# A change to a kernel

A Trainium2 kernel in raw Bass. Each change is traced through the code before it is run; then its result is given, and at the end why.

## The inputs

From the reference program:

~~~python
kernel_name = 'mk_xattn_ffn_d1_seqx_r4_30f332'
~~~

The reference program's inputs, by name, type and shape:

~~~text
x: float32 [8, 100, 256]
ctx_1024: float32 [8, 361, 256]
L0_xattn_Wq: float32 [256, 256]
L0_xattn_bq: float32 [256]
L0_xattn_Wk: float32 [256, 256]
L0_xattn_bk: float32 [256]
L0_xattn_Wv: float32 [256, 256]
L0_xattn_bv: float32 [256]
L0_xattn_Wo: float32 [256, 256]
L0_xattn_bo: float32 [256]
L0_ffn_router_w: float32 [256, 8]
L0_ffn_expert_bias: float32 [8]
L0_ffn_w1: float32 [8, 256, 256]
L0_ffn_w2: float32 [8, 256, 256]
L0_ffn_w3: float32 [8, 256, 256]
L0_ffn_sw1: float32 [256, 256]
L0_ffn_sw2: float32 [256, 256]
L0_ffn_sw3: float32 [256, 256]
~~~

## The kernel

This version passes the check below. Parts that the changes do not touch are left out, as marked.

~~~python
from contextlib import ExitStack
from typing import Any, NamedTuple
import numpy as np
import concourse.bass as bass
from concourse import mybir
F32 = mybir.dt.float32
F32R = mybir.dt.float32r
BF16 = mybir.dt.bfloat16
I32 = mybir.dt.int32
U32 = mybir.dt.uint32
ACT = mybir.ActivationFunctionType
ALU = mybir.AluOpType
AX_X = mybir.AxisListType.X
P = 128
BANK = 512
EPS = 1e-5
PARTS = 3
RUNS = [(0, 3, 0), (1, 3, 48), (2, 1, 99)]
# ... lines 19 to 28 left out
def at(n):
    return Step(n // 2, n % 2)
# ... lines 31 to 34 left out
def wait_count(eng, sem, count):
    if isinstance(count, int) and count <= 0:
        return
    eng.wait_ge(sem, count)
def xattn_ffn(nc, x, ctx_in, wq, bq, wk, bk, wv, bv, wo, bo, router_w, expert_bias,
              w1, w2, w3, sw1, sw2, sw3, out):
    B, SQ, D = x.shape
    SK = ctx_in.shape[1]
    H = 16
    HD = D // H
    E, _, F = w1.shape
    KC = D // P
    FC = F // P
    TC = (SK + P - 1) // P
# ... lines 49 to 51 left out
    HG = 4
    G = H // HG
    GQ = HG * SQ
    COPIES = sum(k for _, k, _ in RUNS)
    ROWS = COPIES * HD + PARTS
    ONES = 96
    NT = B * SQ
    HALF = NT // 2
    HB = B // 2
    HM = H // KC
    SCALE = HD ** -0.5
    S_BANKS = TC
    TOPK = 2
# ... lines 65 to 67 left out
    UP = KC * 2 * F
# ... lines 69 to 72 left out
    with ExitStack() as ctx:
        def place(offset, name, shape, dt=F32):
            return nc.alloc_sbuf_tensor_at(name, shape, dt, offset=offset)
# ... lines 76 to 85 left out
        def sem(name):
            return ctx.enter_context(nc.semaphore(name))
# ... lines 88 to 95 left out
        xnT = place(early, "xnT", [P, KC, NT])
        qf = place(early + 4 * KC * NT, "qf", [P, KC, NT])
        qr = place(early + 8 * KC * NT, "qr", [P, KC, NT])
        qp = place(early + 12 * KC * NT, "qp", [P, PARTS, KC, NT], BF16)
        early += 12 * KC * NT + 2 * PARTS * KC * NT
        wkv_sb = place(early, "wkv_sb", [P, 2, KC, D])
        wq_sb = place(early + 8 * KC * D, "wq_sb", [P, KC, D])
        bv_wide = place(early + 12 * KC * D, "bv_wide", [P, KC, SQ])
# ... lines 104 to 109 stand in the diff
        part_at = take(4 * (4 * KC * D + 4 * KC * SKP))
        wkv_part = [place(part_at + i * 8 * KC * D, f"wkv_part{i}", [P, 2, KC, D], F32R) for i in range(2)]
        ct_at = part_at + 16 * KC * D
        ct_part = [[place(ct_at + (2 * i + j) * 4 * KC * SKP, f"ct_part{i}_{j}", [P, KC, SKP], F32R) for j in range(2)]
                   for i in range(2)]
        xT_part = [[sb(f"xT_part0_{i}", [P, KC, HALF], F32R) for i in range(2)],
# ... lines 116 to 129 left out
        kr = place(kr_at, "kr", [P, KC, SK])
        kp = place(kr_at + 2912, "kp", [P, KC, PARTS, SK], BF16)
# ... lines 132 to 142 left out
        identb = sb("identb", [P, P], BF16)
        half_neg = sb("half_neg", [P, B])
        wo_sb = sb("wo_sb", [P, KC, D])
        bq_col = sb("bq_col", [P, KC])
# ... lines 147 to 152 left out
        x_all = sb("x_all", [SQ, B, D])
# ... lines 154 to 160 left out
        mp = [sb(f"mp{i}", [SQ, PARTS, HM], BF16) for i in range(2)]
# ... lines 162 to 188 left out
        earlier = sb("earlier", [SQ, SQ], BF16)
# ... lines 190 to 213 left out
        k_dram = [nc.dram_tensor(f"k_parts{i}", [KC, HM, HD, PARTS, SK], BF16, kind="Internal").ap() for i in range(3)]
        bank = [ctx.enter_context(nc.psum_tensor(f"bank{i}", [P, BANK], F32)) for i in range(8)]
        s_bank = bank[0:3]
        o_bank = bank[3]
        m_bank = bank[4:6]
        MID = range(5, 13)
# ... lines 220 to 227 stand in the diff
                   (bank[4][:, 0:SQ], bank[4][:, SQ:2 * SQ]),
                   (bank[6][:, 0:SQ], bank[6][:, SQ:2 * SQ])]
        logits_bank = [bank[6][0:E, 0:HALF], bank[5][0:E, 0:2 * SQ], bank[7][0:E, 0:2 * SQ]]
        lg_bank = [bank[5][0:SQ, 256:256 + 6 * E], bank[7][0:SQ, 256:256 + 2 * E]]
        rank_bank = [bank[3][0:SQ, 0:6 * E], bank[7][0:SQ, 320:320 + 2 * E]]
# ... lines 233 to 241 left out
        s_ident = sem("ident_ready")
        s_const = sem("consts_ready")
        s_kones = sem("k_stack_ones")
        s_noshift = sem("shift_rows_zeroed")
# ... lines 246 to 249 left out
        d_x = sem("x_in")
        d_wkv = [sem("wk_in"), sem("wv_in")]
        d_wq = sem("wq_in")
# ... lines 253 to 255 left out
        s_wkv_lo = sem("wkv_lo_ready")
        s_vec = sem("vector_chain")
        s_gp = sem("pool_chain")
# ... lines 259 to 261 left out
        s_xt_mm = sem("xn_transposed")
        s_xt = sem("xnT_ready")
        s_q_mm = sem("q_projected")
# ... lines 265 to 270 stand in the diff
        s_ct_hi = sem("ctxT_hi_ready")
        s_ct_lo = sem("ctxT_lo_ready")
        s_k_mm = sem("k_projected")
        s_k_ev = sem("k_evacuated")
        s_v_mm = sem("v_projected")
        s_v_ev = sem("v_evacuated")
        s_kp = sem("k_parts_ready")
        d_k = [sem(f"k_parts_stored_m{m}") for m in range(KC)]
        d_kst = [[sem(f"k_stack{i}_in_m{m}") for m in range(KC)] for i in range(2)]
        s_bv = sem("bv_spread")
        s_bias_mm = sem("bv_times_wo_done")
        s_bias = sem("output_bias_ready")
# ... lines 283 to 286 left out
        s_mt_ev = sem("shift_evacuated")
# ... lines 288 to 348 left out
        ROUTE = [range(B - 2), range(B - 2, B)]
# ... lines 350 to 357 left out
        def half_batches(half):
            return range(half * HB, half * HB + HB)
        def tokens(part, c, first, last):
            half = first // HALF
            return xT_part[half][part][:, c, first - half * HALF:last - half * HALF]
# ... lines 363 to 368 stand in the diff
            down = [t[:, i, 2 * UP:EW].rearrange("p (c k n) -> p c k n", c=FC, k=2) for t in (w, raw)]
            return ((w[:, i, 0:UP], w[:, i, UP:2 * UP], raw[:, i, UP:2 * UP]),
                    (down[0][:, :, 0, :], down[0][:, :, 1, :], down[1][:, :, 1, :]))
        @block.sync
        def _(sp):
            def load_ctx(b):
                wait_count(sp, s_ct_mm, KC * (b.n - 1))
                sp.dma_start(cx[b.odd][:, 0:TC - 1, :], row(ctx_in, b.n)[0:(TC - 1) * P, :].rearrange(
                    "(c p) d -> p c d", p=P)).then_inc(d_cx[b.odd], 16)
# ... lines 378 to 384 stand in the diff
                if b.n >= 2:
                    sp.wait_ge(s_s_mm, TC * (G * (b.n - 2) + G // KC * (m + 1)))
                    sp.sem_inc(s_apart, 1)
                for _, parts, first in RUNS:
                    sp.dma_start(kst[b.odd][first:first + parts * HD, m * HM:(m + 1) * HM, 0:SK],
                                 k_dram[b.n % 3][m][:, :, 0:parts, :].rearrange("h d k t -> (d k) h t")
                                 ).then_inc(d_kst[b.odd][m], 16)
            def store_q(half, m):
                cols = slice(half * HALF, (half + 1) * HALF)
                sp.wait_ge(s_qp, KC * half + m + 1)
# ... lines 395 to 405 stand in the diff
                    sp.wait_ge(s_wkv_lo, 2)
                    sp.wait_ge(s_bias, 1)
                    sp.wait_ge(d_q[1], 16 * KC)
                elif e < 5:
                    sp.wait_ge(s_s_mm, TC * G * HB)
                elif e == 5:
                    sp.wait_ge(s_ct_mm, KC * B)
                    sp.wait_ge(s_kp, KC * B)
                elif e < E:
                    sp.wait_ge(s_s_mm, TC * G * (B - E + e + 1))
# ... lines 416 to 418 left out
                first, second, third = (sw1, sw3, sw2) if e == E else (w1[e], w3[e], w2[e])
                for dst, w in ((up_raw[:, :, 0, :], first), (up_raw[:, :, 1, :], second), (down_raw[:, :, 1, :], third)):
                    sp.dma_start(dst, w.rearrange("(c p) n -> p c n", p=P)).then_inc(d_w[e], 16)
            def store_rows(batches):
                first, last = batches[0], batches[-1] + 1
# ... lines 424 to 430 stand in the diff
            sp.dma_start(wkv_sb[:, 1, :, :], wv.rearrange("(c p) n -> p c n", p=P)).then_inc(d_wkv[1], 16)
            sp.dma_start(wq_sb[:, :, :], wq.rearrange("(c p) n -> p c n", p=P)).then_inc(d_wq, 16)
            sp.dma_start(bq_col[:, :], bq.rearrange("(c p) -> p c", p=P), allow_slow_non_contiguous=True).then_inc(d_bias, 16)
            sp.dma_start(bk_col[:, :], bk.rearrange("(c p) -> p c", p=P), allow_slow_non_contiguous=True).then_inc(d_bias, 16)
            load_ctx(at(1))
# ... lines 436 to 438 left out
            sp.dma_start(rw_sb[:, :, :], router_w.rearrange("(c p) e -> p c e", p=P)).then_inc(d_late, 16)
            sp.dma_start(eb_row[:, :], expert_bias.partition_broadcast(SQ)).then_inc(d_late, 16)
# ... lines 441 to 464 stand in the diff
                if i.n + 3 < B:
                    for m in range(KC):
# ... lines 467 to 472 stand in the diff
            store_rows(LN2[0])
            store_rows(LN2[1])
# ... lines 475 to 484 left out
            for b in range(B):
                sp.wait_ge(s_acc, b + 1)
                sp.dma_start(out[b], x_all[:, b, :]).then_inc(d_out, 16)
            sp.wait_ge(d_out, 16 * B)
        @block.gpsimd
        def _(gp):
            gp.memset(ident[:, :], 0.0).then_inc(s_ones, 1)
            gp.memset(identb[:, :], 0.0).then_inc(s_ones, 1)
            gp.wait_ge(s_ones, 2)
            for t in (ident, identb):
                gp.affine_select(out=t[:, :], in_=t[:, :], compare_op=ALU.not_equal, fill=1.0, base=0,
                                 pattern=[[-1, P]], channel_multiplier=1).then_inc(s_ident, 1)
            gp.memset(half_neg[:, :], -0.5).then_inc(s_gp, 1)
            pair_of_ones = float(np.array([0x3F803F80], np.uint32).view(np.float32)[0])
            for i in range(2):
                gp.memset(kst[i][:, :, SK:SKP], 0.0).then_inc(s_kones, 1)
            gp.wait_ge(s_kones, 2)
            for i in range(2):
# ... lines 503 to 511 stand in the diff
                gp.tensor_tensor(rstd[:, cols], var_eps[:, cols], half_neg[0:SQ, cols], ALU.pow).then_inc(s_rstd, 1)
            gp.wait_ge(s_gp, 1)
            for half in range(2):
                rstd_of(half + 1, half_batches(half))
            gp.wait_ge(s_const, 4)
            for i in range(2):
                v = vaug[i][:, TC - 1, :, :].rearrange("p h d -> p (h d)")
                gp.affine_select(out=v, in_=v, compare_op=ALU.is_ge, fill=0.0, base=LAST - 1,
                                 pattern=[[0, 2 * D]], channel_multiplier=-1).then_inc(s_gp, 1)
# ... lines 521 to 525 left out
            gp.wait_ge(s_rconst, 1)
            gp.affine_select(out=earlier[:, :], in_=earlier[:, :], compare_op=ALU.is_gt, fill=0.0, base=0,
# ... lines 528 to 543 stand in the diff
                for n, (upper, lower, raw) in enumerate(weight_parts(e)):
                    wait_count(gp, s_mp, shifts + n if shifts else 0)
# ... lines 546 to 548 left out
                    ins = gp.tensor_tensor(lower, raw, upper.bitcast(F32), ALU.subtract)
                ins.then_inc(s_w, 1)
# ... lines 551 to 584 left out
                if r + XG < BLOCKS:
                    gather(r + XG)
# ... lines 587 to 595 stand in the diff
            def xn_transposed(half):
                cols = slice(half * HALF, (half + 1) * HALF)
                for c in range(KC):
                    act.wait_ge(s_xt_mm, KC * half + c + 1)
                    act.activation(xnT[:, c, cols], bank[2 * half + c][:, 0:HALF], ACT.Copy).then_inc(s_xt, 1)
            def query(half):
# ... lines 602 to 616 stand in the diff
                act.wait_ge(s_v_mm, 2 * b.n + 1)
                act.activation(vaug[b.odd][:, 0:TC - 1, :, HD:2 * HD],
                               g_bank[0][:, 0:(TC - 1) * D].rearrange("p (c h d) -> p c h d", h=H, d=HD),
                               ACT.Copy).then_inc(s_v_ev, 1)
                act.wait_ge(s_v_mm, 2 * b.n + 2)
                act.activation(vaug[b.odd][0:LAST, TC - 1, :, HD:2 * HD],
                               g_bank[1][0:LAST, 0:D].rearrange("p (h d) -> p h d", d=HD),
                               ACT.Copy).then_inc(s_v_ev, 1)
# ... lines 625 to 631 stand in the diff
                    act.wait_ge(s_s_mm, TC * (G * b.n + g) + n + 1)
                    act.activation(probs[g % 2][:, c, :], s_bank[c][:, 0:GQ], ACT.Exp, scale=SCALE).then_inc(s_exp, 1)
                    if n == 1 and evacuate_next:
                        evacuate_shift(b.plus(1), 0)
            def evacuate_sums(b):
                act.wait_ge(s_pv, G * (b.n + 1) + PV0)
                act.activation(sums[:, :], o_bank[:, 0:G * SQ], ACT.Copy).then_inc(s_sums, 1)
            def evacuate_heads(b):
                act.wait_ge(s_ht_mm, b.n + 1)
                act.activation(headsT[:, :, :], g_bank[0][:, 0:KC * SQ].rearrange("p (c q) -> p c q", c=KC),
                               ACT.Copy).then_inc(s_ht, 1)
            def weights_hi(e):
                act.wait_ge(d_w[e], 48)
                for upper, _, raw in weight_parts(e):
                    ins = act.activation(upper, raw, ACT.Copy)
                ins.then_inc(s_w_hi_act, 1)
            def xn2_hi(n):
                cols = (X2[n][0] * SQ, (X2[n][-1] + 1) * SQ)
                act.wait_ge(s_x2_mm, n + 1)
                for c in range(KC):
                    ins = act.activation(tokens(0, c, *cols), x2_bank[n][c], ACT.Copy)
                ins.then_inc(s_x2_hi, 1)
            def logits_transposed(n):
                cols = (slice(0, HALF), slice(HALF, (B - 2) * SQ), slice((B - 2) * SQ, NT))[n]
# ... lines 656 to 666 left out
            def hidden_hi(u):
# ... lines 668 to 670 left out
                act.activation(hTb[u % 2][0][:, :, 0:rows],
                               ht_bank[u % 2][:, 0:FC * P].rearrange("p (c t) -> p c t", c=FC)[:, :, 0:rows],
                               ACT.Copy).then_inc(s_hhi, 1)
            def rows_hi(r):
                act.wait_ge(s_tx, r + 1)
                wait_count(act, s_up, FRONT + r - XB + 1)
                act.activation(xTb[r % XB][0][:, :, :], xt_bank[r % 2][:, 0:KC * P].rearrange("p (c t) -> p c t", c=KC),
                               ACT.Copy).then_inc(s_xhi, 1)
            def down_lo(u):
                if units[u][0]:
# ... lines 681 to 686 stand in the diff
                act.activation(wkv_part[0][:, i, :, :], wkv_sb[:, i, :, :], ACT.Copy).then_inc(s_wkv_hi, 1)
            act.wait_ge(d_bias, 32)
# ... lines 689 to 703 stand in the diff
                if project:
                    ctx_hi(i.plus(3))
                if i.n == B - 2:
                    xn2_hi(0)
# ... lines 708 to 714 stand in the diff
                    if g == 0 and project:
                        for m in range(KC):
                            evacuate_k(i.plus(3), m)
# ... lines 718 to 730 left out
            act.activation(rw_part[0][:, :, :], rw_sb[:, :, :], ACT.Copy).then_inc(s_rw_hi, 1)
# ... lines 732 to 750 left out
            act.activation(idsT[:, :], ids_bank, ACT.Copy).then_inc(s_ids, 1)
# ... lines 752 to 763 left out
        def _(pe):
            def ctx_transposes(b):
                pe.wait_ge(d_cx[b.odd], 32 * (b.pair + 1))
                wait_count(pe, s_m_rd, H * (b.n - 2))
                for c in range(KC):
                    for t in range(TC):
                        mm = pe.transpose(m_bank[c][:, t * P:(t + 1) * P], cx[b.odd][:, t, c * P:(c + 1) * P], ident[:, :])
                    mm.then_inc(s_ct_mm, 1)
# ... lines 772 to 780 stand in the diff
                        mm = pe.matmul(g_bank[m][:, 0:SKE], wkv_part[wi][:, 0, c, m * P:(m + 1) * P],
                                       ct_part[b.odd][ci][:, c, 0:SKE], start=(n == 0), stop=(n == KC * len(PASSES) - 1))
                        n += 1
                mm.then_inc(s_k_mm, 1)
# ... lines 785 to 795 stand in the diff
                        for ci, wi in PASSES:
                            mm = pe.matmul(dst, ct_part[b.odd][ci][:, c, t * P:(t + 1) * P], wkv_part[wi][:, 1, c, :],
                                           start=(n == 0), stop=(n == KC * len(PASSES) - 1))
                            n += 1
                    if t >= TC - 2:
                        mm.then_inc(s_v_mm, 1)
            def max_scores(b, h, banks=max_banks):
                if banks[h] in banks[:h]:
                    last = max(k for k in range(h) if banks[k] == banks[h])
                    pe.wait_ge(s_m_rd, H * b.n + last + 1)
                pe.matmul(bank[banks[h]][0:SQ, 0:SK], queries(b, 0, ROWS, h), kst[b.odd][0:ROWS, h, 0:SK],
# ... lines 807 to 816 stand in the diff
                pe.wait_ge(s_exp, TC * (G * b.n + g - 1) + chunk_order(g - 1).index(c) + 1 + EXP0)
                for j in range(HG):
                    h = HG * g + j
                    mm = pe.matmul(s_bank[c][:, j * SQ:(j + 1) * SQ], kst[b.odd][0:ROWS, h, c * P:(c + 1) * P],
                                   queries(b, 0, ROWS, h), start=True, stop=True)
                mm.then_inc(s_s_mm, 1)
            def context(b, g):
                for n, c in enumerate(chunk_order(g)):
                    pe.wait_ge(s_exp, TC * (G * b.n + g) + n + 1 + EXP0)
# ... lines 826 to 842 left out
            def attn_out(b):
                pe.wait_ge(s_ht, b.n + 1)
                for c in range(KC):
                    mm = pe.matmul(g_bank[0][0:SQ, 0:D], headsT[:, c, :], wo_sb[:, c, :], start=(c == 0), stop=(c == KC - 1))
# ... lines 847 to 853 stand in the diff
                    for j, b in enumerate(half_batches(half)):
# ... lines 855 to 902 stand in the diff
                    pe.wait_ge(s_m_rd, H * (B - 1))
                if n == 1:
                    pe.wait_ge(s_m_rd, H * B)
# ... lines 906 to 913 left out
            def logits_of(n):
                cols = ((0, HALF), (HALF, (B - 2) * SQ), ((B - 2) * SQ, NT))[n]
# ... lines 916 to 928 left out
            def iteration(i, project=True, maxima=True, before=True, ahead=2):
# ... lines 930 to 936 left out
                for g in range(G):
                    if g % (G // KC) == 0:
                        pe.wait_ge(s_mt_ev, KC * i.n + g // (G // KC) + 1)
                    def maximum(j):
                        h = HG * g + j
# ... lines 942 to 949 stand in the diff
                            else:
                                pe.wait_ge(s_v_ev, 2 * (i.n + 2))
                        if maxima:
                            max_scores(i.plus(1), h)
                    if g == 0:
                        for n in range(TC):
                            if n == TC - 1:
                                pe.wait_ge(s_mt_ev, KC * (i.n + 1))
                            scores(i, g, n)
                        if project:
                            pe.wait_ge(s_ct_lo, KC * (i.n + 4))
# ... lines 961 to 1043 left out
            def ids(n):
                pe.wait_ge(s_onehot, n + 1)
                first, last = ROUTE[n][0] * TOPK, (ROUTE[n][-1] + 1) * TOPK
# ... lines 1047 to 1064 left out
            def up(u, expert=None):
# ... lines 1066 to 1074 left out
                for c in range(KC):
                    for wi, xi in PASSES:
                        xs = xTb[i % XB][xi][:, c, :] if routed else tokens(xi, c, i * SQ, (i + 1) * SQ)
                        first = wi * UP + c * 2 * F
# ... lines 1079 to 1090 left out
            def down(u, expert=None):
# ... lines 1092 to 1097 left out
                for c in range(FC):
                    first = 2 * UP + c * 2 * D
                    pe.matmul(dst[0:rows, 0:2 * D], hTb[u % 2][0][:, c, 0:rows], w[:, first:first + 2 * D],
                              start=(c == 0), stop=False)
                for c in range(FC):
                    first = 2 * UP + c * 2 * D
# ... lines 1104 to 1145 left out
        def _(ve):
            chain = [0]
            def link(ins):
                chain[0] += 1
                ins.then_inc(s_vec, 1)
                ve.wait_ge(s_vec, chain[0])
            ve.sem_inc(s_o_ev, O0)
            for i in range(2):
                ve.memset(cx[i][:, TC - 1, :], 0.0).then_inc(s_const, 1)
            for i in range(2):
                ve.memset(vaug[i][:, :, :, :], 1.0).then_inc(s_const, 1)
            ve.memset(earlier[:, :], 1.0).then_inc(s_rconst, 1)
            ve.memset(ones[:, :], 1.0)
# ... lines 1159 to 1164 stand in the diff
            def var_and_eps(batches):
                first, last = batches[0], batches[-1]
                for b in batches:
                    ins = row_stats(b)
                link(ins)
                for b in batches:
                    ins = ve.bn_aggr(mv[:, b, :], stats[:, b, :])
                link(ins)
                ve.tensor_scalar(var_eps[:, first:last + 1], mv[:, first:last + 1, 1], EPS, None, ALU.add).then_inc(s_var, 1)
            def normalise_x(ready, round_, batches):
                ve.wait_ge(s_rstd, round_)
                for b in batches:
                    ve.tensor_scalar(xn[:, b, :], x_all[:, b, :], mv[:, b, 0:1], rstd[:, b:b + 1],
                                     ALU.subtract, ALU.mult).then_inc(ready, 1)
            def cut_query(half):
                cols = slice(half * HALF, (half + 1) * HALF)
                for m in range(KC):
                    ve.wait_ge(s_qf, KC * half + m + 1)
                    link(ve.tensor_tensor(qr[:, m, cols], qf[:, m, cols], qp[:, 0, m, cols], ALU.subtract))
                    link(ve.tensor_copy(qp[:, 1, m, cols], qr[:, m, cols]))
                    ve.tensor_tensor(qp[:, 2, m, cols], qr[:, m, cols], qp[:, 1, m, cols], ALU.subtract).then_inc(s_qp, 1)
            def ctx_lo(b):
                for c in range(KC):
                    ve.wait_ge(s_ct_hi, KC * b.n + c + 1)
                    ve.tensor_tensor(ct_part[b.odd][1][:, c, :], m_bank[c][:, 0:SKP],
                                     ct_part[b.odd][0][:, c, :].bitcast(F32), ALU.subtract).then_inc(s_ct_lo, 1)
# ... lines 1191 to 1221 left out
            def normalise(b):
# ... lines 1223 to 1226 left out
                ve.tensor_tensor(heads_q[:, :, :], both[:, :, HD:2 * HD],
                                 rden[:, :].unsqueeze(2).to_broadcast([SQ, H, HD]), ALU.mult).then_inc(s_norm, 1)
            def add_attn_out(b):
                ve.wait_ge(s_o_mm, b.n + 1)
                row = x_all[:, bass.ds(b.n, 1), :].rearrange("q a d -> q (a d)")
                ve.tensor_tensor(row, g_bank[0][0:SQ, 0:D], row, ALU.add).then_inc(s_o_ev, 1)
            def weights_lo(i):
# ... lines 1234 to 1240 stand in the diff
            weights_lo(0)
# ... lines 1242 to 1258 stand in the diff
                    ctx_lo(i.plus(3))
                if maxima:
                    maxima_and_shifts(i.plus(1), before)
                elif before:
                    normalise(i.plus(-1))
            def xn2_lo(n):
                cols = (X2[n][0] * SQ, (X2[n][-1] + 1) * SQ)
                ve.wait_ge(s_x2_hi, n + 1)
                for c in range(KC):
                    ins = ve.tensor_tensor(tokens(1, c, *cols), x2_bank[n][c], tokens(0, c, *cols).bitcast(F32),
                                           ALU.subtract)
                ins.then_inc(s_x2_lo, 1)
            def router_constants():
                ve.wait_ge(d_late, 16 * LATE)
                ve.wait_ge(s_rw_hi, 1)
                ve.tensor_tensor(rw_part[1][:, :, :], rw_sb[:, :, :], rw_part[0][:, :, :].bitcast(F32),
                                 ALU.subtract).then_inc(s_rw_lo, 1)
# ... lines 1276 to 1282 left out
                link(ve.tensor_scalar(run_i[:, :], part_i[:, :], VB - 1, None, ALU.bitwise_and))
                link(ve.tensor_copy(run_of[:, :], run_i[:, :]))
                ve.tensor_scalar(same_v[:, :], count_f[:, 0:VB], run_of[:, 0:1], float(-FAR), ALU.is_equal, ALU.mult)
                link(ve.tensor_scalar(before_v[:, :], count_f[:, 0:VB], run_of[:, 0:1], None, ALU.is_lt))
                ve.tensor_tensor(before_v[:, :], before_v[:, :], same_v[:, :], ALU.add)
# ... lines 1288 to 1293 stand in the diff
            var_and_eps(LN2[0])
            iteration(at(3))
            normalise_x(s_xn2, 3, LN2[0])
            iteration(at(4))
            ve.wait_ge(s_o_ev, HB + O0)
# ... lines 1299 to 1325 left out
            def top_of(n):
                for b in ROUTE[n]:
                    ins = ve.max(top8[:, b, :], biased[:, b, :])
                link(ins)
                for b in ROUTE[n]:
                    ins = ve.max_index(top8_i[:, b, :], top8[:, b, :], biased[:, b, :])
                link(ins)
            def choose(n):
                for b in ROUTE[n]:
                    ins = ve.tensor_tensor(is12[:, b, :, :], count_f[0:SQ, 0:E].unsqueeze(1).to_broadcast([SQ, TOPK, E]),
# ... lines 1336 to 1339 left out
            def slots_of(n):
                many = len(ROUTE[n])
                ve.wait_ge(s_rank_mm, n + 1)
                for k in range(TOPK):
                    ins = ve.tensor_tensor(picked[:, span(n), k, :], rank_bank[n].rearrange("q (b e) -> q b e", e=E),
# ... lines 1345 to 1352 left out
            def onehots(n):
                first, last = ROUTE[n][0] * TOPK, (ROUTE[n][-1] + 1) * TOPK
# ... lines 1355 to 1364 left out
                for k in range(2):
                    ins = ve.tensor_tensor(block_onehot[:, first:last, k, :], block_hit[:, 0:many, :],
# ... lines 1367 to 1369 left out
            def gates_of(n):
                for k in range(TOPK):
                    ins = ve.tensor_tensor(picked[:, span(n), k, :], is12[:, span(n), k, :], score[:, span(n), :], ALU.mult)
# ... lines 1373 to 1415 left out
            def weights_lo_of(e):
                ve.wait_ge(s_w_hi_act, e - 5)
                for upper, lower, raw in weight_parts(e):
                    ins = ve.tensor_tensor(lower, raw, upper.bitcast(F32), ALU.subtract)
# ... lines 1420 to 1499 left out
~~~

## The check

Each version is built for the chip and then run in the instruction-level simulator with its race detector on. The run must end, and the outputs must be finite and agree with the reference within bounds. A version can fail by a data race, a semaphore race, a deadlock, NaN or inf, wrong values, a read of memory that it has not written, or a refusal by the build. The simulator fills memory that was never written with NaN and refuses most reads of bytes that still belong to an earlier tile. The race detector takes semaphore waits and drains, with what follows from them, as order. Queue order serves between TensorE's matmuls and transposes, except in the row-tile case below; on another engine it does not order a compute instruction's write after an earlier compute instruction's read, whatever the distance. It also counts as data races, when nothing orders them, two engines on one PSUM bank and 32-partition quadrant, reads included; two matmuls from different row tiles of one tiling mode into one bank and quadrant; and two Pool instructions in which different Q7 cores both read or both write the same 16 partitions, the cores being counted from each operand's start partition. A wait on an engine's compute instruction covers its earlier compute instructions. Most reads of SBUF or PSUM bytes last written under another tensor's name are refused, padding included.

## Change 1, to the kernel above

~~~diff
--- before.py
+++ after.py
@@ -104,6 +104,8 @@
         bo_rows = place(early + 12 * KC * D + 4 * KC * SQ, "bo_rows", [SQ, D])
         middle = wb_at + 3 * ONE
         qst = [place(middle, "qst0", [ROWS, H, HALF], BF16)]
+        select = place(middle + 2 * H * HALF, "select", [P, PARTS, HM, ROWS + 1], BF16)
+        kp_ahead = place(middle + 2 * H * HALF + 2 * PARTS * HM * (ROWS + 1), "kp_ahead", [P, KC, PARTS, SK], BF16)
         cx = [place(middle + 2 * ONE + i * 4 * TC * D, f"cx{i}", [P, TC, D]) for i in range(2)]
         kf = place(middle + 2 * ONE + 8 * TC * D, "kf", [P, KC, SK])
         kst = [place(wb_at + (6 + i) * ONE, f"kst{i}", [ROWS, H, SKP], BF16) for i in range(2)]
@@ -220,8 +222,9 @@
         max_banks = [4 + h % 2 for h in range(MID.start)]
         max_banks += [(5, 7, 4)[(h - MID.start) % 3] for h in MID]
         max_banks += [4 + (h - MID.stop) % 2 for h in range(MID.stop, H)]
-        first_max_banks = [(4, 5, 1, 2)[h % 4] for h in range(H)]
-        mt_bank = [b[ONES:ONES + PARTS, 0:HM * SQ // 2].bitcast(BF16) for b in (bank[7], bank[0])]
+        first_max_banks = [4 + h % 2 for h in range(H)]
+        sel_banks = (0, 1, 2, 0)
+        first_mt_bank, *mt_bank = [b[ONES:ONES + PARTS, 0:HM * SQ // 2].bitcast(BF16) for b in (bank[3], bank[7], bank[0])]
         g_bank = bank[6:8]
         x2_bank = [(bank[4][:, 0:HALF], bank[5][:, 0:HALF]),
                    (bank[4][:, 0:2 * SQ], bank[4][:, 2 * SQ:4 * SQ]),
@@ -265,6 +268,10 @@
         s_qf = sem("qf_ready")
         s_qp = sem("q_parts_ready")
         d_q = [sem(f"q_parts_stored{i}") for i in range(2)]
+        s_noshift_first = sem("first_shift_rows_zeroed")
+        s_select = sem("select_ready")
+        s_sel_mm = sem("first_stack_selected")
+        s_sel_ev = sem("first_stack_evacuated")
         d_qst = [sem(f"q_stack_in{i}") for i in range(2)]
         d_cx = [sem(f"ctx_in{i}") for i in range(2)]
         s_ct_mm = sem("ctx_transposed")
@@ -363,6 +370,12 @@
         def queries(b, first, last, heads):
             cols = slice(b.n % HB * SQ, (b.n % HB + 1) * SQ)
             return qst[b.n // HB][first:last, heads, cols]
+        def kp_of(b):
+            return kp_ahead if b.n == 1 else kp
+        def kp_free(b):
+            return 16 * (b.n - (b.n in (1, 2)))
+        def shift_bank(b, m):
+            return first_mt_bank if b.n == 0 and m == 0 else mt_bank[m]
         def weight_parts(e):
             w, raw = (ws, ws_raw) if e == E else (wb, wb_raw)
             i = 0 if e == E else e
@@ -378,7 +391,7 @@
                 sp.dma_start(cx[b.odd][0:LAST, TC - 1, :], row(ctx_in, b.n)[(TC - 1) * P:SK, :]).then_inc(d_cx[b.odd], 16)
             def store_k(b, m):
                 sp.wait_ge(s_kp, KC * b.n + m + 1)
-                sp.dma_start(k_dram[b.n % 3][m].rearrange("h d k t -> (h d) k t"), kp[:, m, :, :]).then_inc(d_k[m], 16)
+                sp.dma_start(k_dram[b.n % 3][m].rearrange("h d k t -> (h d) k t"), kp_of(b)[:, m, :, :]).then_inc(d_k[m], 16)
             def stack_k(b, m):
                 sp.wait_ge(d_k[m], 16 * (b.n + 1))
                 sp.sem_inc(s_apart, 1)
@@ -395,11 +408,12 @@
                 sp.dma_start(q_dram[:, m * P:(m + 1) * P, cols].rearrange("q p t -> p q t"),
                              qp[:, :, m, cols]).then_inc(d_q[half], 16)
             def stack_q_parts(half):
-                cols = slice(half * HALF, (half + 1) * HALF)
+                built = 0 if half else SQ
+                cols = slice(half * HALF + built, (half + 1) * HALF)
                 sp.wait_ge(d_q[half], 16 * KC)
                 for part, copies, first in RUNS:
                     for k in range(copies):
-                        sp.dma_start(qst[half][first + k:first + copies * HD:copies, :, :],
+                        sp.dma_start(qst[half][first + k:first + copies * HD:copies, :, built:HALF],
                                      q_dram[part, :, cols].rearrange("(h d) t -> d h t", d=HD)).then_inc(d_qst[half], 16)
             def load_weights(e):
                 if e < 3:
@@ -424,7 +438,8 @@
                 sp.wait_ge(s_xn2, last)
                 sp.dma_start(xn_dram[first * SQ:last * SQ, :].rearrange("(b q) d -> q b d", q=SQ),
                              xn[:, first:last, :]).then_inc(d_xn, 16)
-            sp.dma_start(x_all[:, :, :], x.rearrange("b q d -> q b d")).then_inc(d_x, 16)
+            for first, last in ((0, 96), (96, SQ)):
+                sp.dma_start(x_all[first:last, :, :], x[:, first:last, :].rearrange("b q d -> q b d")).then_inc(d_x, 16)
             sp.wait_ge(s_const, 2)
             load_ctx(at(0))
             sp.dma_start(wkv_sb[:, 0, :, :], wk.rearrange("(c p) n -> p c n", p=P)).then_inc(d_wkv[0], 16)
@@ -441,24 +456,20 @@
             load_ctx(at(2))
             sp.wait_ge(s_kones, 6)
             store_k(at(0), 0)
+            store_k(at(0), 1)
+            stack_k(at(0), 0)
             store_q(0, 0)
-            store_k(at(0), 1)
+            store_k(at(1), 0)
             store_q(0, 1)
-            stack_k(at(0), 0)
+            stack_k(at(0), 1)
+            store_k(at(1), 1)
             stack_q_parts(0)
-            stack_k(at(0), 1)
-            store_k(at(1), 0)
-            store_k(at(1), 1)
             stack_k(at(1), 0)
             stack_k(at(1), 1)
+            load_ctx(at(3))
             store_k(at(2), 0)
             store_k(at(2), 1)
-            for m in range(KC):
-                store_q(1, m)
-            load_ctx(at(3))
             def iteration(i, weights):
-                if i.n == 0:
-                    stack_q_parts(1)
                 if i.n + 4 < B:
                     load_ctx(i.plus(4))
                 stack_k(i.plus(2), 0)
@@ -467,6 +478,10 @@
                         store_k(i.plus(3), m)
                 load_weights(weights)
                 stack_k(i.plus(2), 1)
+                if i.n == 0:
+                    for m in range(KC):
+                        store_q(1, m)
+                    stack_q_parts(1)
             for n, e in enumerate((E, 0, 1, 2, 3, 4)):
                 iteration(at(n), e)
             load_weights(5)
@@ -503,9 +518,8 @@
                 gp.memset(kst[i][ONES:ROWS, :, SK - 1:SK], 1.0).then_inc(s_kones, 1)
                 gp.memset(kst[i][ONES:ROWS, :, 0:SK - 1].bitcast(F32), pair_of_ones).then_inc(s_kones, 1)
             gp.wait_ge(s_kones, 6)
-            for q in qst:
-                gp.memset(q[ONES:ONES + PARTS, :, :].bitcast(F32), 0.0).then_inc(s_noshift, 1)
-            gp.wait_ge(s_noshift, 2)
+            gp.memset(qst[1][ONES:ONES + PARTS, :, :].bitcast(F32), 0.0).then_inc(s_noshift, 1)
+            gp.wait_ge(s_noshift, 1)
             def rstd_of(round_, batches):
                 cols = slice(batches[0], batches[-1] + 1)
                 gp.wait_ge(s_var, round_)
@@ -528,16 +542,17 @@
                              pattern=[[1, SQ]], channel_multiplier=-1).then_inc(s_iota, 1)
             gp.wait_ge(s_iota, 5)
             def split_k(b):
+                parts = kp_of(b)
                 for m in range(KC):
                     n = 2 * (KC * b.n + m) + 3
                     gp.wait_ge(s_k_ev, KC * b.n + m + 1)
-                    gp.tensor_tensor(kr[:, m, :], kf[:, m, :], kp[:, m, 0, :], ALU.subtract).then_inc(s_gp, 1)
+                    gp.tensor_tensor(kr[:, m, :], kf[:, m, :], parts[:, m, 0, :], ALU.subtract).then_inc(s_gp, 1)
                     gp.wait_ge(s_gp, n + 1)
-                    wait_count(gp, d_k[m], 16 * b.n)
+                    wait_count(gp, d_k[m], kp_free(b))
                     gp.sem_inc(s_apart, 1)
-                    gp.tensor_copy(kp[:, m, 1, :], kr[:, m, :]).then_inc(s_gp, 1)
+                    gp.tensor_copy(parts[:, m, 1, :], kr[:, m, :]).then_inc(s_gp, 1)
                     gp.wait_ge(s_gp, n + 2)
-                    gp.tensor_tensor(kp[:, m, 2, :], kr[:, m, :], kp[:, m, 1, :], ALU.subtract).then_inc(s_kp, 1)
+                    gp.tensor_tensor(parts[:, m, 2, :], kr[:, m, :], parts[:, m, 1, :], ALU.subtract).then_inc(s_kp, 1)
             cuts = [0]
             def cut_weights(e, shifts=0):
                 gp.wait_ge(d_w[e], 48)
@@ -587,9 +602,9 @@
         @block.scalar
         def _(act):
             act.sem_inc(s_exp, EXP0)
-            q_bank = [bank[4:6], bank[0:2]]
+            q_bank = bank[0:2]
             def ctx_hi(b):
-                wait_count(act, s_v_mm, 2 * (b.n - 1))
+                wait_count(act, s_v_mm, 2 * (b.n - 1) if b.n > 1 else 0)
                 for c in range(KC):
                     act.wait_ge(s_ct_mm, KC * b.n + c + 1)
                     act.activation(ct_part[b.odd][0][:, c, :], m_bank[c][:, 0:SKP], ACT.Copy).then_inc(s_ct_hi, 1)
@@ -602,15 +617,15 @@
                 cols = slice(half * HALF, (half + 1) * HALF)
                 for m in range(KC):
                     act.wait_ge(s_q_mm, KC * half + m + 1)
-                    act.activation(qf[:, m, cols], q_bank[half][m][:, 0:HALF], ACT.Identity, bias=bq_col[:, m:m + 1])
-                    act.activation(qp[:, 0, m, cols], q_bank[half][m][:, 0:HALF], ACT.Identity,
+                    act.activation(qf[:, m, cols], q_bank[m][:, 0:HALF], ACT.Identity, bias=bq_col[:, m:m + 1])
+                    act.activation(qp[:, 0, m, cols], q_bank[m][:, 0:HALF], ACT.Identity,
                                    bias=bq_col[:, m:m + 1]).then_inc(s_qf, 1)
             def evacuate_k(b, m):
                 wait_count(act, s_kp, KC * (b.n - 1) + m + 1)
-                wait_count(act, d_k[m], 16 * b.n)
+                wait_count(act, d_k[m], kp_free(b))
                 act.wait_ge(s_k_mm, KC * b.n + m + 1)
                 act.activation(kf[:, m, :], g_bank[m][:, 0:SK], ACT.Identity, bias=bk_col[:, m:m + 1])
-                act.activation(kp[:, m, 0, :], g_bank[m][:, 0:SK], ACT.Identity,
+                act.activation(kp_of(b)[:, m, 0, :], g_bank[m][:, 0:SK], ACT.Identity,
                                bias=bk_col[:, m:m + 1]).then_inc(s_k_ev, 1)
             def evacuate_v(b):
                 wait_count(act, s_pv, G * (b.n - 1) + PV0)
@@ -625,7 +640,7 @@
             def evacuate_shift(b, m):
                 act.wait_ge(s_mt_mm, KC * b.n + m + 1)
                 act.activation(queries(b, ONES, ONES + PARTS, slice(m * HM, (m + 1) * HM)),
-                               mt_bank[m].rearrange("s (h q) -> s h q", h=HM), ACT.Copy).then_inc(s_mt_ev, 1)
+                               shift_bank(b, m).rearrange("s (h q) -> s h q", h=HM), ACT.Copy).then_inc(s_mt_ev, 1)
             def exponentials(b, g, evacuate_next=False):
                 act.wait_ge(s_pv, G * b.n + g - 1 + PV0)
                 for n, c in enumerate(chunk_order(g)):
@@ -681,6 +696,11 @@
                     act.wait_ge(s_dn, u + 1)
                     wait_count(act, s_y, u - 1)
                     act.activation(yc[u % 2][:, :], y_bank[u % 2][:, D:2 * D], ACT.Copy).then_inc(s_yc, 1)
+            def first_stack(n):
+                act.wait_ge(s_sel_mm, n + 1)
+                act.activation(qst[0][0:ROWS, n * HG:(n + 1) * HG, 0:SQ],
+                               bank[sel_banks[n]][0:ROWS, 0:GQ].rearrange("s (h q) -> s h q", h=HG),
+                               ACT.Copy).then_inc(s_sel_ev, 1)
             ctx_hi(at(0))
             for i in range(2):
                 act.wait_ge(d_wkv[i], 16)
@@ -689,15 +709,19 @@
             evacuate_k(at(0), 0)
             xn_transposed(0)
             evacuate_k(at(0), 1)
+            ctx_hi(at(1))
             query(0)
+            for m in range(KC):
+                evacuate_k(at(1), m)
             act.wait_ge(s_gp, 3)
             evacuate_v(at(0))
-            ctx_hi(at(1))
-            for m in range(KC):
-                evacuate_k(at(1), m)
+            act.wait_ge(s_noshift_first, 1)
+            for n in range(G):
+                first_stack(n)
+            ctx_hi(at(2))
             xn_transposed(1)
             query(1)
-            ctx_hi(at(2))
+            evacuate_v(at(1))
             for m in range(KC):
                 evacuate_k(at(2), m)
             def iteration(i, project=True, maxima=True, before=True):
@@ -708,7 +732,7 @@
                 evacuate_shift(i, 1)
                 if before:
                     evacuate_sums(i.plus(-1))
-                if maxima:
+                if maxima and before:
                     evacuate_v(i.plus(1))
                 for g in range(G):
                     exponentials(i, g, evacuate_next=maxima and g == G - 1)
@@ -772,9 +796,10 @@
             def project_k(b, m):
                 if m == 0:
                     pe.wait_ge(s_ct_lo, KC * (b.n + 1))
-                wait_count(pe, s_v_ev, 1 + m if b.n == 1 else 2 * b.n - 3 + m)
-                if b.n == 2:
-                    pe.wait_ge(s_k_ev, KC + m + 1)
+                if b.n in (1, 3):
+                    pe.wait_ge(s_k_ev, KC * (b.n - 1) + m + 1)
+                elif b.n:
+                    pe.wait_ge(s_v_ev, 3 + m if b.n == 2 else 2 * b.n - 3 + m)
                 n = 0
                 for c in range(KC):
                     for wi, ci in PASSES:
@@ -785,11 +810,16 @@
             def project_v(b, chunks=range(TC), ahead=2):
                 for t in chunks:
                     if t == 0:
-                        pe.wait_ge(s_k_ev, KC * min(b.n + 2, B) if b.n else KC)
-                        if not (isinstance(b.pair, int) and b.n < 2):
+                        if b.n == 1:
+                            pe.wait_ge(s_v_ev, 1)
+                        else:
+                            pe.wait_ge(s_k_ev, KC * min(b.n + 2, B))
+                        if b.n > 1:
                             pe.wait_ge(s_o_ev, b.n - ahead + O0)
-                    if t == TC - 1 and b.n > 0:
-                        pe.wait_ge(s_mt_ev, KC * (b.n + 1 - ahead) + 1 if b.n > 1 else 1)
+                    if t == TC - 1 and b.n == 1:
+                        pe.wait_ge(s_v_ev, 2)
+                    if t == TC - 1 and b.n > 1:
+                        pe.wait_ge(s_mt_ev, KC * (b.n + 1 - ahead) + 1)
                     dst = g_bank[0][:, t * D:(t + 1) * D] if t < TC - 1 else g_bank[1][:, 0:D]
                     n = 0
                     for c in range(KC):
@@ -807,10 +837,10 @@
                           start=True, stop=True).then_inc(s_m_mm, 1)
             def shift_transpose(b, m):
                 pe.wait_ge(s_mp, KC * b.n + m + 1)
-                if m == 0:
+                if m == 0 and b.n:
                     pe.wait_ge(s_m_rd, H * b.n + MID.stop)
                 for h in range(HM):
-                    mm = pe.transpose(mt_bank[m][:, h * SQ:(h + 1) * SQ], mp[m][:, :, h], identb[0:SQ, 0:SQ])
+                    mm = pe.transpose(shift_bank(b, m)[:, h * SQ:(h + 1) * SQ], mp[m][:, :, h], identb[0:SQ, 0:SQ])
                 mm.then_inc(s_mt_mm, 1)
             def scores(b, g, n):
                 c = chunk_order(g)[n]
@@ -847,7 +877,7 @@
                 mm.then_inc(s_o_mm, 1)
             pe.sem_inc(s_pv, PV0)
             pe.wait_ge(s_ident, 2)
-            q_bank = [bank[4:6], bank[0:2]]
+            q_bank = bank[0:2]
             def xn_transposes(half):
                 pe.wait_ge(s_xn, HB * (half + 1))
                 for c in range(KC):
@@ -855,48 +885,65 @@
                         mm = pe.transpose(bank[2 * half + c][:, j * SQ:(j + 1) * SQ], xn[:, b, c * P:(c + 1) * P],
                                           ident[0:SQ, 0:SQ])
                     mm.then_inc(s_xt_mm, 1)
-            def query(half):
-                pe.wait_ge(d_wq, 16)
-                pe.wait_ge(s_xt, KC * (half + 1))
-                for m in range(KC):
-                    for c in range(KC):
-                        mm = pe.matmul(q_bank[half][m][:, 0:HALF], wq_sb[:, c, m * P:(m + 1) * P],
-                                       xnT[:, c, half * HALF:(half + 1) * HALF], start=(c == 0), stop=(c == KC - 1))
-                    mm.then_inc(s_q_mm, 1)
+            def query(half, m):
+                if m == 0:
+                    pe.wait_ge(d_wq, 16)
+                    pe.wait_ge(s_xt, KC * (half + 1))
+                for c in range(KC):
+                    mm = pe.matmul(q_bank[m][:, 0:HALF], wq_sb[:, c, m * P:(m + 1) * P],
+                                   xnT[:, c, half * HALF:(half + 1) * HALF], start=(c == 0), stop=(c == KC - 1))
+                mm.then_inc(s_q_mm, 1)
+            def select_heads(n):
+                m = n // 2
+                pe.wait_ge(s_qp, m + 1)
+                if sel_banks[n] in sel_banks[:n]:
+                    pe.wait_ge(s_sel_ev, sel_banks.index(sel_banks[n]) + 1)
+                for j in range(HG):
+                    for part in range(PARTS):
+                        mm = pe.matmul(bank[sel_banks[n]][0:ROWS, j * SQ:(j + 1) * SQ], select[:, part, n * HG % HM + j, 0:ROWS],
+                                       qp[:, part, m, 0:SQ], start=(part == 0), stop=(part == PARTS - 1))
+                mm.then_inc(s_sel_mm, 1)
             ctx_transposes(at(0))
             pe.wait_ge(s_wkv_lo, 1)
             project_k(at(0), 0)
             xn_transposes(0)
             project_k(at(0), 1)
-            query(0)
-            pe.wait_ge(s_wkv_lo, 2)
-            project_v(at(0))
-            pe.wait_ge(s_qf, KC)
             ctx_transposes(at(1))
+            for m in range(KC):
+                query(0, m)
+            for m in range(KC):
+                project_k(at(1), m)
             pe.wait_ge(s_bv, 1)
             for c in range(KC):
                 mm = pe.matmul(o_bank[0:SQ, 0:D], bv_wide[:, c, :], wo_sb[:, c, :], start=(c == 0), stop=(c == KC - 1))
             mm.then_inc(s_bias_mm, 1)
-            for m in range(KC):
-                project_k(at(1), m)
-            pe.wait_ge(s_bias, 1)
-            xn_transposes(1)
-            query(1)
+            pe.wait_ge(s_wkv_lo, 2)
+            project_v(at(0))
+            pe.wait_ge(s_select, 1)
+            pe.wait_ge(s_qf, KC)
+            for n in range(G):
+                select_heads(n)
             ctx_transposes(at(2))
-            for m in range(KC):
-                project_k(at(2), m)
-            project_v(at(1), [0])
+            pe.wait_ge(s_ct_lo, 3 * KC)
+            pe.wait_ge(s_noshift_first, 1)
+            pe.wait_ge(s_noshift, 1)
+            pe.wait_ge(s_sel_ev, G)
+            for h in range(H):
+                if h % HM == 0:
+                    pe.wait_ge(d_kst[0][h // HM], 16 * len(RUNS))
+                max_scores(at(0), h, first_max_banks)
+                if h == 2:
+                    pe.wait_ge(s_bias, 1)
+                    xn_transposes(1)
+                if h in (4, 5):
+                    query(1, h - 4)
+                if h in (7, 8, 9):
+                    project_v(at(1), [h - 7])
+                if h in (11, 12):
+                    project_k(at(2), h - 11)
+                if h == H - 2:
+                    shift_transpose(at(0), 0)
             pe.wait_ge(s_qf, 2 * KC)
-            pe.wait_ge(s_noshift, 2)
-            pe.wait_ge(d_qst[0], 16 * COPIES)
-            for m in range(KC):
-                pe.wait_ge(d_kst[0][m], 16 * len(RUNS))
-                for h in range(m * HM, (m + 1) * HM):
-                    max_scores(at(0), h, first_max_banks)
-                    if h == HM:
-                        project_v(at(1), [1])
-            shift_transpose(at(0), 0)
-            project_v(at(1), [2])
             def xn2_transposes(n):
                 pe.wait_ge(s_xn2, X2[n][-1] + 1)
                 if n == 0:
@@ -942,8 +989,8 @@
                         if maxima and h % HM == 0:
                             m = h // HM
                             pe.wait_ge(d_kst[i.plus(1).odd][m], 16 * len(RUNS) * (i.plus(1).pair + 1))
-                            if i.n + 1 == HB:
-                                pe.wait_ge(d_qst[1], 16 * COPIES)
+                            if i.n + 1 in (1, HB):
+                                pe.wait_ge(d_qst[(i.n + 1) // HB], 16 * COPIES)
                         if maxima and max_banks[h] not in max_banks[:h] and max_banks[h] == 7:
                             if project:
                                 pe.wait_ge(s_k_ev, KC * (i.n + 4))
@@ -1159,6 +1206,7 @@
             for i in range(2):
                 ve.memset(id_scale[i * VB:(i + 1) * VB, :], (float(FAR), 1.0)[i])
             ve.memset(expert_of[VB:P, :], 0.0)
+            ve.memset(qst[0][ONES:ONES + PARTS, :, :].bitcast(F32), 0.0).then_inc(s_noshift_first, 1)
             def row_stats(b):
                 r = x_all[:, bass.ds(b, 1), :].rearrange("q a d -> q (a d)")
                 return ve.bn_stats(stats[:, bass.ds(b, 1), :].rearrange("q a s -> q (a s)"), r)
@@ -1234,7 +1282,15 @@
                 ve.wait_ge(s_wkv_hi, i + 1)
                 ve.tensor_tensor(wkv_part[1][:, i, :, :], wkv_sb[:, i, :, :], wkv_part[0][:, i, :, :].bitcast(F32),
                                  ALU.subtract).then_inc(s_wkv_lo, 1)
-            ve.wait_ge(d_x, 16)
+            def selection():
+                ve.wait_ge(s_ident, 2)
+                link(ve.memset(select[:, :, :, :].rearrange("p k h r -> p (k h r)").bitcast(F32), 0.0))
+                for part, copies, first in RUNS:
+                    ins = ve.tensor_copy(
+                        select[:, part, :, first:first + copies * HD].rearrange("p h (d k) -> p h d k", k=copies),
+                        identb[:, :].rearrange("p (h d) -> p h d", d=HD).unsqueeze(3).to_broadcast([P, HM, HD, copies]))
+                ins.then_inc(s_select, 1)
+            ve.wait_ge(d_x, 32)
             for half in range(2):
                 var_and_eps(half_batches(half))
             ctx_lo(at(0))
@@ -1242,17 +1298,17 @@
             for half in range(2):
                 normalise_x(s_xn, half + 1, half_batches(half))
             weights_lo(1)
+            selection()
+            ctx_lo(at(1))
             ve.wait_ge(d_late, 16 * LATE)
             ve.tensor_copy(bv_wide[:, :, :], bv_col[:, :].unsqueeze(2).to_broadcast([P, KC, SQ])).then_inc(s_bv, 1)
             cut_query(0)
-            ctx_lo(at(1))
             ve.wait_ge(s_bias_mm, 1)
             ve.tensor_tensor(out_bias[:, :], o_bank[0:SQ, 0:D], bo_rows[:, :], ALU.add).then_inc(s_bias, 1)
+            ctx_lo(at(2))
             ve.wait_ge(s_bias, 1)
             link(ve.tensor_tensor(x_all[:, :, :], x_all[:, :, :],
                                   out_bias[:, :].unsqueeze(1).to_broadcast([SQ, B, D]), ALU.add))
-            cut_query(1)
-            ctx_lo(at(2))
             maxima_and_shifts(at(0), banks=first_max_banks)
             def iteration(i, project=True, maxima=True, before=True):
                 if project:
@@ -1288,6 +1344,7 @@
                 ve.tensor_copy(id_part[:, :, :, :], id_bits[:, :, :, :])
                 link(ve.tensor_scalar(expert_of[0:VB, :], expert_i[0:VB, :], 1.0 / FAR, None, ALU.mult))
             iteration(at(0), before=False)
+            cut_query(1)
             iteration(at(1))
             iteration(at(2))
             ve.wait_ge(s_o_ev, 2 + O0)
~~~

### Trace

1. The diff in order.
   - New `select` and `kp_ahead` behind `qst0`.
   - `first_max_banks` becomes banks 4/5, `sel_banks` is (0,1,2,0), and the first shift transpose moves to bank 3.
   - Four new semaphores and the helpers `kp_of`, `kp_free`, `shift_bank`.
   - SP: `store_k` source, `stack_q_parts(0)` skips columns 0:SQ, `x_all` arrives in two DMAs, the prologue is reordered, and `store_q(1)` moves into iteration 0.
   - Pool: only `qst[1]` is zeroed, and `split_k` uses `kp_of`/`kp_free`.
   - ACT: `q_bank` is banks 0:2, `first_stack` is new, and `evacuate_v(at(1))` moves to the prologue.
   - PE: new waits in `project_k`/`project_v`, `select_heads`, and an interleaved first `max_scores` loop.
   - DVE: zeroes `qst[0]` rows 96:99, adds `selection`, waits `d_x` 32, and runs `cut_query(1)` after iteration 0.

2. Shapes. `RUNS` gives HD=16, so D=256, KC=2, HM=8, G=4, COPIES=7, ROWS=115. The `at(n)` calls and HB fit B=8. SQ exceeds 96, and 4*SQ fits a bank of 512. The shift rows are 96:99.

3. Space of the new tensors. `select` takes 2*3*8*116 = 5568 bytes. `kp_ahead` takes 12*SK, at most 4368 for SK=364, which the 2912-byte offset of `kp` implies. With SQ near 100, `qst0` takes 12800, for a total of 22736. `cx` starts at `middle + 2 * ONE`, and `kst` (32*SKP bytes) stands in steps of ONE, so 2*ONE is about 24 KiB if ONE holds one `kst`. The definition of ONE is left out. Weights 3 and 4 land there after `s_s_mm >= TC*G*HB`. PE has read `select` by then, and SP has waited `d_k[m] >= 32` in `stack_k(at(1), m)`, which covers the DMA reads of `kp_ahead`.

4. Does the selection reproduce the stack? The DMA puts d, copy k in row `first + k + d*copies`. `selection` sets `select[p, part, h, first + d*copies + k]` from identb column 16h+d, the same row. For n=0..3, `n * HG % HM + j` gives heads 0-3, 4-7, 0-3, 4-7 with m=0,0,1,1, and the output slice is heads 4n to 4n+3. Columns 96:99 of `select` stay zero, so `first_stack` writes zero shift rows. The product is one bf16 value times 1, exact. A start flag clears bits, not data (the Trainium skill's PSUM page), so the finished column groups of one bank survive. The layout is right.

5. Who writes `qst[0]` before its first read? DVE writes rows 96:99 and increments `s_noshift_first`; ACT waits for it, then writes rows 0:115, columns 0:SQ. The DMAs write only columns SQ:HALF, in rows other than 96:99. PE waits `s_sel_ev` 4 and `s_noshift_first` for batch 0, and `d_qst[0] >= 16*7` at i.n+1 == 1 for batch 1. At i.n+1 == 4 the index is 1. No pair is left unordered.

6. Can the count on `d_k` be met by the wrong store? `kp_free` gives 0, 0, 16, 48, 64 for b=0..4. For b=2 the wait of 16 stands for store 0. SP issues `store_k(at(0),0)`, then `stack_k(at(0),0)` waits 16, and only later `store_k(at(1),0)`. For m=1, `stack_k(at(0),1)` precedes `store_k(at(1),1)`. Stores 2 come after `stack_k(at(1),m)` waited 32, so 48 means all three. `kf` reuse is held by `s_kp`. The DMA page's warning about two transfers sharing a semaphore is met by this order. For `d_x`, the only wait printed is for the full 32.

7. Banks 6 and 7.
   - k(1) waits `s_k_ev` 1+m.
   - v(0) waits `s_k_ev` 4.
   - v(1) waits `s_v_ev` 1 at t=0 and 2 at t=2.
   - k(2) waits `s_v_ev` 3+m, with `evacuate_v(at(1))` now in the prologue.
   - k(3) waits `s_k_ev` 5+m.
   
   v(2) waits `s_k_ev` 8 and `s_mt_ev` 3. Each wait names the reader of the bank's previous contents.

8. Banks 0 to 3. `query(0)` writes 0 and 1 after `s_xt` 2. `select_heads` waits `s_qf` 2, and n=3 waits `s_sel_ev` 1 for bank 0. `xn_transposes(1)` writes 2 and 3 after `s_sel_ev` 4 and `s_bias`, the DVE read of bank 3. `query(1,0)` waits `s_xt` 4, so bank 3 is free when `shift_transpose(at(0), 0)` comes at h=14. Context output to bank 3 follows `s_mt_ev >= 1`. Scores in 0 to 2 follow `s_qf` 4 and the `s_xt` wait. Its new first use as a shift bank therefore collides with nothing.

9. Banks 4 and 5. `ctx_transposes(at(1))` follows `s_ct_lo` 2 from `project_k(at(0),0)`; transposes 2 follow 4. `max_scores` starts after `s_ct_lo` 6, and from h=2 waits `s_m_rd` h-1. Transposes 3 wait `s_m_rd` 16.

10. Deadlock in the prologue?
    - PE `select_heads` needs `s_qp` from `cut_query(0)`, which needs `s_qf` from ACT `query(0)`, earlier on every queue.
    - ACT `evacuate_k(at(1))` needs `s_kp` 1 and 2 from Pool, which needs only `s_k_ev`.
    - ACT `first_stack` needs PE, whose preceding `project_v(at(0))` needs `s_k_ev` 4, already behind on ACT.
    - k(2) at h=11 needs `evacuate_v(at(1))`, behind ACT `query(1)`; PE issues query(1) at h=4 and 5 and v(1) by h=9.
    - `d_kst[0][1]` at h=8 sits behind `store_q(0,1)` and `store_k(at(1),0)`, both supplied.
    
    No cycle appears.

11. The shift transpose at h=14 waits `s_mp` 1. Would DVE need head 15 first? The body of `maxima_and_shifts` is left out. mp[0] holds heads 0 to 7, whose maxima are issued by then, and nothing printed ties it to head 15.

12. The late `store_q(1)`. SP waits `s_qp` 3 after iteration 0's loads, and DVE gives it after its iteration 0. That DVE iteration needs context 3 (loaded in the prologue), kst 1 and qst 0, all issued before. `load_weights(0)` in iteration 1 waits `d_q[1]` 32, issued before it. This wait also covers `select_heads` reading `qp`, since `query(1)` follows it on PE, where matmuls complete in order. Batch 4 needs `d_qst[1]` only in iteration 3.

13. Legality. `selection` uses at most four dims and starts at partition 0; the memset at 96:99 stays in one quadrant. Select matmuls are K=128, M=115, N=SQ, into one bank. ACT reads fp32 PSUM and writes bf16 SBUF. All are allowed.

14. Weighing. The riskiest new access is the second stack in bank 0 and the reuse of banks 2 and 3 after it, closed by `s_sel_ev` and, for bank 3, `s_bias`; next is the `kp` reuse with two stores per semaphore, closed by the SP order. What remains are the left-out lines around mp[0] and ONE. The forecast is a pass.

Verdict before the run: it passes the check (chance of passing: 81 in 100).

### Result

The version passed the check. It also gave the right result on a Trainium2 chip.

## Why change 1 passed

A near version failed with a data race:

~~~text
PsumBankConflict: PSUM bank conflict (core 0): PE WRITE(bank1) and the earlier Activation READ(bank1) both use PSUM bank 1, partitions 0-31, and nothing orders them: the earlier instruction is Activation instruction #16 and engine PE is only synchronized with Activation instructions through #14.
Prior Instruction I-887 : ACT Activation out=[dt.bfloat16@qp_56_set+800:[[4800, 128], [1, 400]]] in=[dt.float32@bank1_set:[[512, 128], [1, 400]], dt.float32@bq_col_123_set+1:[[2, 128], [1, 1]], 1, 0] func=ActivationFunctionType.Identity  update:S[qf_ready]++1
[cut]
~~~

From that version to this one:

~~~diff
--- before.py
+++ after.py
@@ -714,10 +714,10 @@
             for m in range(KC):
                 evacuate_k(at(1), m)
+            act.wait_ge(s_gp, 3)
+            evacuate_v(at(0))
             act.wait_ge(s_noshift_first, 1)
             for n in range(G):
                 first_stack(n)
             ctx_hi(at(2))
-            act.wait_ge(s_gp, 3)
-            evacuate_v(at(0))
             xn_transposed(1)
             query(1)
@@ -918,10 +918,12 @@
                 mm = pe.matmul(o_bank[0:SQ, 0:D], bv_wide[:, c, :], wo_sb[:, c, :], start=(c == 0), stop=(c == KC - 1))
             mm.then_inc(s_bias_mm, 1)
+            pe.wait_ge(s_wkv_lo, 2)
+            project_v(at(0))
             pe.wait_ge(s_select, 1)
+            pe.wait_ge(s_qf, KC)
             for n in range(G):
                 select_heads(n)
             ctx_transposes(at(2))
             pe.wait_ge(s_ct_lo, 3 * KC)
-            pe.wait_ge(s_wkv_lo, 2)
             pe.wait_ge(s_noshift_first, 1)
             pe.wait_ge(s_noshift, 1)
@@ -931,15 +933,13 @@
                     pe.wait_ge(d_kst[0][h // HM], 16 * len(RUNS))
                 max_scores(at(0), h, first_max_banks)
-                if h in (1, 2, 3):
-                    project_v(at(0), [h - 1])
-                if h == 4:
+                if h == 2:
                     pe.wait_ge(s_bias, 1)
                     xn_transposes(1)
-                if h in (6, 7):
-                    query(1, h - 6)
-                if h in (8, 9, 10):
-                    project_v(at(1), [h - 8])
-                if h in (12, 13):
-                    project_k(at(2), h - 12)
+                if h in (4, 5):
+                    query(1, h - 4)
+                if h in (7, 8, 9):
+                    project_v(at(1), [h - 7])
+                if h in (11, 12):
+                    project_k(at(2), h - 11)
                 if h == H - 2:
                     shift_transpose(at(0), 0)
~~~

The tightest place is the new selection write to banks 0 and 1, after the query's. PE `query(0, m)` fills bank m. ACT then reads it twice, into `qf` and into `qp[:, 0, m, cols]`. `select_heads(0)` and `select_heads(1)` next overwrite banks 0 and 1.

Both select calls have m=0, so each waits only `s_qp` 1. Through `cut_query(0)` that implies `s_qf` 1, the reads of bank 0. The bank 1 reads need `s_qf` 2.

In the near version nothing on PE supplied that count. Counting the printed ACT activations gives 12 before `query(0)`: #14 ends m=0, and #16 is the bank 1 read that writes `qp`. This matches the message's Activation READ(bank1), "through #14" and `qf_ready`. The PE write is not named, but is likely `select_heads(1)`.

Here `pe.wait_ge(s_qf, KC)` stands before the loop. `project_v(at(0))`, now also ahead of it, waits `s_k_ev` 4; ACT reaches that count after `query(0)`, so under the check's stated rule it gives the same order. Each alone should suffice; neither was run alone.

The deciding rule comes from the message and the check: two engines on one bank and quadrant must be ordered. The Trainium skill's PSUM page calls such overlap a hardware error. For the second selection into bank 0, n=3 waits `s_sel_ev` 1.

The trace in hindsight. The forecast was right. Step 8 decided it: "`select_heads` waits `s_qf` 2" is the wait the near version lacked. Step 7 noted `s_k_ev` 4 for v(0) but neither step linked it to bank 1.
Step 10 is false in part: Pool "needs only `s_k_ev`". Ahead of `split_k` in the same queue stand waits on `s_var`, `s_const` 4, `s_rconst` 1 and `s_iota` 5. The suppliers of the first three, on DVE, precede `ctx_lo(at(0))`; the one printed supplier of `s_iota` is Pool itself, and the others are left out. No cycle follows from what is printed.
Step 3 rested on the left-out ONE, step 11 on the left-out body of `maxima_and_shifts`. The pass settles both for these shapes. The message's 400 columns fit HALF=4*100, as steps 2 and 3 assumed.

To carry over. When a change reuses PSUM banks for a second product, check each bank's overwrite against the count released by its last reader: a wait on data derived from bank 0 need not cover the reads of bank 1.
